# A change to a kernel

A Trainium2 kernel in raw Bass. Each change is traced through the code before it is run; then its result is given, and at the end why.

## The inputs

From the reference program:

~~~python
kernel_name = 'mk_gnn_resnorm_d4_gnn_r8_02c6bc'
~~~

The reference program's inputs, by name, type and shape:

~~~text
x: float32 [6250, 48]
src: int32 [200000]
dst: int32 [200000]
edge_attr_40: float32 [200000, 40]
edge_weight: float32 [200000]
node_type_119: int32 [6250]
node_vec: float32 [6250]
L0_gnn_w_rel1: float32 [48, 48]
L0_gnn_w_root1: float32 [48, 48]
L0_gnn_b1: float32 [48]
L0_gnn_w_rel2: float32 [48, 48]
L0_gnn_w_root2: float32 [48, 48]
L0_gnn_b2: float32 [48]
L3_gnn_W1: float32 [48, 40]
L3_gnn_b1: float32 [48]
L3_gnn_W2: float32 [48, 48]
L3_gnn_b2: float32 [48]
L3_gnn_emb: float32 [119, 32]
L3_gnn_adaptW: float32 [32, 32]
L3_gnn_gamma: float32 [48]
L3_gnn_beta: float32 [48]
~~~

## The kernel

This version passes the check below. Parts that the changes do not touch are left out, as marked.

~~~python
import concourse.bass as bass
from concourse import mybir
from contextlib import ExitStack, contextmanager
F32 = mybir.dt.float32
I32 = mybir.dt.int32
BF16 = mybir.dt.bfloat16
ALU = mybir.AluOpType
ACT = mybir.ActivationFunctionType
AX = mybir.AxisListType.X
ds = bass.ds
N_NODES, D = 6250, 48
N_EDGES = 200000
R, G, NEL = 40, 32, 119
P = 128
TILES = -(-N_NODES // P)
LAST = N_NODES - (TILES - 1) * P
PAD_NODE = TILES * P - 1
D1 = D + 1
BT = 7
BLOCKS = TILES // BT
HALF = BT * P // 2
HALVES = 2 * BLOCKS
CH = 7
CHUNKS = TILES // CH
ROW = TILES * HALF
MAT = HALVES * P * ROW
UNIT = 64
UPH = HALF // UNIT
GRP = 8
EC = 1568
GROUPS = EC // GRP
UNR = 4
QP, QG = 112, 14
QROW = QG * P
E_PAD = EC * P
EXP_BIT = 0x40000000
ADDR_MASK = 0x03FFFFFF
MAT_ROWS = MAT + GRP * P
ACC_ROWS = TILES * P + P
K_L1, A_L1 = 5, 0.8
K_L2, A_L2 = 10, 0.1
PASSES = 2 + K_L1 + K_L2
BG_PASSES = 7
BG_GRP = GROUPS // (BG_PASSES * BLOCKS)
BG_BLOCKS = BG_PASSES * BLOCKS
EPS = 1e-5
CUTOFF = 6.0
PI = 3.141592653589793
SMALL, SHRINK = 2.0 ** 50, 2.0 ** -70
SCAT = 16 * GROUPS
assert BLOCKS * BT == TILES and CHUNKS * CH == TILES and BG_GRP * BG_PASSES * BLOCKS == GROUPS
WORK = BG_GRP * GRP * D1 + 4 * GRP * G + 2 * GRP + GRP * G + 2 * GRP * P
assert UPH * UNIT == HALF and QP * QROW == E_PAD and MAT_ROWS < EXP_BIT >> 4
class Steps:
    def __init__(self, eng, sem):
        self.eng, self.sem, self.base, self.n = eng, sem, 0, 0
    def done(self, ins):
        ins.then_inc(self.sem, 1)
        self.n += 1
        self.eng.wait_ge(self.sem, self.base + self.n)
    @contextmanager
    def loop(self, end, per):
        base, n = self.base, self.n
        with self.eng.Fori(0, end) as i:
            self.base, self.n = base + n + i * per, 0
            yield i
            assert self.n == per, (self.n, per)
        self.base, self.n = base, n + end * per
def gnn_kernel(nc, x, src, dst, edge_attr, edge_weight, node_type, node_vec,
# ... lines 70 to 72 left out
    with ctx:
        def sb(name, shape, dt=F32):
            return ctx.enter_context(nc.sbuf_tensor(name, shape, dt))
        def pb(name):
            return ctx.enter_context(nc.psum_tensor(name, [P, 512], F32))
        def sem(name):
            return ctx.enter_context(nc.semaphore(name))
        def scratch(name, shape, dt=F32):
            if debug and name in debug:
                return debug[name]
            return nc.dram_tensor(name, shape, dt).ap()
        C_d = scratch("C_d", [MAT_ROWS, 1])
        W_d = scratch("W_d", [MAT_ROWS, 1])
# ... lines 86 to 90 left out
        ea_d = scratch("ea_d", [E_PAD, R])
# ... lines 92 to 99 left out
        X = sb("X", [P, TILES, D])
        B = sb("B", [P, TILES, D])
        TMP = sb("TMP", [P, TILES, D])
        ST = sb("ST", [P, 2 * HALF])
# ... lines 104 to 113 left out
        before = sb("before", [P, P], BF16)
# ... lines 115 to 123 left out
        EA = sb("EA", [P, BG_GRP, GRP, R])
# ... lines 125 to 129 left out
        need = sb("need", [1, GROUPS], I32)
# ... lines 131 to 135 left out
        IS = [sb(f"IS{u}", [P, GRP], I32) for u in range(UNR)]
        JS = [sb(f"JS{u}", [P, GRP], I32) for u in range(2)]
        VS = [sb(f"VS{u}", [P, GRP]) for u in range(UNR)]
# ... lines 139 to 146 left out
        at = 0
        def carve(words, dt=F32, of=None, rows=P):
            nonlocal at
            v = (work if of is None else of)[0:rows, at:at + words]
            at += words
            return v if dt == F32 else v.bitcast(dt)
        rng = carve(2 * QG, rows=QP).rearrange("p (k g) -> p k g", k=2)
        rngw = carve(8 * GRP, rows=GROUPS // 2).rearrange("p (k h c) -> p k h c", k=2, h=2)
        ov = carve(4 * GRP * GRP, rows=GROUPS // 2).rearrange("p (k a b) -> p k a b", k=2, a=GRP)
        pairs = carve(2 * GRP * GRP, rows=GROUPS // 2).rearrange("p (a b) -> p a b", a=GRP)
        need2 = carve(2, I32, rows=GROUPS // 2)
        meet = carve(2, rows=GROUPS // 2)
        prior_i = carve(2, I32, rows=GROUPS // 2)
        prior = carve(2, rows=GROUPS // 2)
        lane = carve(1, I32)
        zi = carve(TILES, I32)
        emb_t = carve(G, rows=NEL)
        embT = carve(NEL, rows=G)
        aW = carve(G, rows=G)
        aWT = carve(G, rows=G)
        e2 = carve(G, rows=NEL)
        W1_t = carve(R, rows=D)
        W2_t = carve(D, rows=D)
        assert at <= WORK
        stab = B[:, :, :].rearrange("p t d -> p (t d)")[:, 0:TILES * G].rearrange("p (t g) -> p t g", g=G)
        dtab = Fb[1][:, :, :].rearrange("p t d -> p (t d)")[:, 0:TILES * (G + 1)].rearrange("p (t g) -> p t g", g=G + 1)
        RT = work[0:D1, 0:BT * P]
        at = 0
        CO = carve(BG_GRP * GRP * D1).rearrange("p (q c k) -> p q c k", q=BG_GRP, c=GRP)
        GS = [carve(GRP * G).rearrange("p (c g) -> p c g", c=GRP) for _ in range(2)]
        GD = [carve(GRP * (G + 1)).rearrange("p (c g) -> p c g", c=GRP) for _ in range(2)]
        prod = carve(GRP * G).rearrange("p (c g) -> p c g", c=GRP)
        eaT = carve(GRP * P, rows=R)
        S1 = carve(GRP * P, rows=D1)
        assert at <= WORK, at
        bank = [pb(f"bank{i}") for i in range(4)]
        pair = [ctx.enter_context(nc.psum_tensor(f"pair{i}", [P, 1024], F32)) for i in range(2)]
# ... lines 184 to 188 left out
        def piece(k, as_int=False):
            return (slot_i if as_int else slot_f)[0:QP, k * QROW:(k + 1) * QROW]
        DI, SI, EW, DF, SF, TI, PI_, UF, LO, HB_, AD, KEY = range(12)
# ... lines 192 to 204 left out
        CF = [carve(GRP * D1, of=slots).rearrange("p (c k) -> p c k", c=GRP) for _ in range(2)]
        HG = [carve(GRP * D1, of=slots).rearrange("p (c k) -> p c k", c=GRP) for _ in range(2)]
        MSG = [carve(GRP * D1, of=slots).rearrange("p (c k) -> p c k", c=GRP) for _ in range(2)]
        SC = [carve(GRP * D1, of=slots).rearrange("p (c k) -> p c k", c=GRP) for _ in range(2)]
        SB_ = [carve(GRP * P, of=slots) for _ in range(2)]
        EQ = [carve(GRP * P, of=slots) for _ in range(2)]
        DB = [carve(GRP * P, of=slots) for _ in range(2)]
        PICK = [carve(GRP * P, of=slots) for _ in range(2)]
        HW = [carve(D, of=slots) for _ in range(2)]
        gam = slot_f[:, GRP * TILES * D1:GRP * TILES * D1 + D]
        bet = slot_f[:, GRP * TILES * D1 + D:GRP * TILES * D1 + 2 * D]
        assert at <= CHUNKS * CH * HALF
        accs = [slot_f[:, k * TILES * D1:(k + 1) * TILES * D1].rearrange("p (t k) -> p t k", t=TILES) for k in range(GRP)]
        s_blank = sem("s_blank")
        s_zero = sem("s_zero")
        s_edges = sem("s_edges")
        s_nodes = sem("s_nodes")
        s_w = sem("s_w")
        s_const = sem("s_const")
        s_Czero = sem("s_Czero")
        s_Wzero = sem("s_Wzero")
        s_scr = sem("s_scr")
        s_lists = sem("s_lists")
        s_tr = sem("s_tr")
        s_tr_act = sem("s_tr_act")
        s_tr_dve = sem("s_tr_dve")
        s_keyd = sem("s_keyd")
        s_rng = sem("s_rng")
        s_rngd = sem("s_rngd")
        s_rngb = sem("s_rngb")
        s_need = sem("s_need")
        s_needd = sem("s_needd")
        s_needl = sem("s_needl")
        s_parts = sem("s_parts")
        s_kb = [sem(f"s_kb{u}") for u in range(2)]
        s_cmp = [sem(f"s_cmp{u}") for u in range(2)]
        s_eq = sem("s_eq")
        s_dd = sem("s_dd")
        s_rdy = sem("s_rdy")
        s_sent = sem("s_sent")
        s_arg = sem("s_arg")
        s_sin = sem("s_sin")
        s_idx = sem("s_idx")
        s_sc = [sem(f"s_sc{k}") for k in range(GRP)]
        s_e2 = sem("s_e2")
        s_e2o = sem("s_e2o")
# ... lines 251 to 278 left out
        s_cf = [sem(f"s_cf{u}") for u in range(2)]
        s_hw = [sem(f"s_hw{u}") for u in range(2)]
        s_pick = sem("s_pick")
        s_picked = sem("s_picked")
        s_rows = sem("s_rows")
        s_hg = [sem(f"s_hg{u}") for u in range(2)]
        s_whole = sem("s_whole")
        s_span = sem("s_span")
        s_msg = sem("s_msg")
        s_sm = sem("s_sm")
        s_smo = sem("s_smo")
        s_acc = sem("s_acc")
        s_gb = sem("s_gb")
        s_y = sem("s_y")
        s_pool = sem("s_pool")
        s_dve = sem("s_dve")
        s_out = sem("s_out")
        s_fence = [sem(f"s_fence{n}") for n in range(2)]
        SCRATCH_DMAS = GRP + 2
        ZEROED = 16 * (BLOCKS + 1)
        FIRST_L2 = 2 + K_L1
        def settle(eng, n):
            eng.sem_inc(s_fence[n], 1)
        block = ctx.enter_context(nc.Block())
        PLAN = [(0, 0, "conv1", False, None, 1), (1, 1, "conv2", True, None, 1),
                (2, 0, "l1", False, None, K_L1 // 2), (1 + K_L1, 0, "l1", True, None, 1),
                (FIRST_L2, 1, "l2", False, 0, BG_PASSES // 2),
                (FIRST_L2 + BG_PASSES - 1, 1, "l2", False, BG_PASSES - 1, 1)]
        PLAN += [(p, p % 2, "l2", p == PASSES - 1, None, 1) for p in range(FIRST_L2 + BG_PASSES, PASSES)]
        def beside_block(beside, j):
            return beside * BLOCKS + j
        def beside_groups(beside, j):
            return (beside * BLOCKS + j) * BG_GRP
        def per_block(kind, beside):
            return (kind == "l1") + (0 if beside is None else 4 * BG_GRP)
        @block.sync
        def _(sp):
            for c in range(CHUNKS):
                sp.sem_inc(s_used[c], 1)
            def load_list(t, a):
                sp.dma_start(t[0:QP - 1, :], a[0:(QP - 1) * QROW].rearrange("(q n) -> q n", n=QROW)).then_inc(s_edges, 16)
                sp.dma_start(t[QP - 1:QP, 0:N_EDGES - (QP - 1) * QROW],
                             a[(QP - 1) * QROW:N_EDGES].rearrange("(q n) -> q n", q=1)).then_inc(s_edges, 16)
            def load_nodes(t, a):
                full = (TILES - 1) * P
                if len(a.shape) == 2:
                    sp.dma_start(t[:, 0:TILES - 1, :], a[0:full, :].rearrange("(t p) d -> p t d", p=P)).then_inc(s_nodes, 16)
                    sp.dma_start(t[0:LAST, TILES - 1, :], a[full:N_NODES, :]).then_inc(s_nodes, 16)
                else:
                    sp.dma_start(t[:, 0:TILES - 1], a[0:full].rearrange("(t p) -> p t", p=P),
                                 allow_slow_non_contiguous=True).then_inc(s_nodes, 16)
                    sp.dma_start(t[0:LAST, TILES - 1:TILES], a[full:N_NODES].rearrange("(p o) -> p o", o=1),
                                 allow_slow_non_contiguous=True).then_inc(s_nodes, 16)
            def load_w(t, a):
                sp.dma_start(t, a).then_inc(s_w, 16)
            row = lambda a: a.rearrange("(o n) -> o n", o=1)
            sp.wait_ge(s_blank, 1)
            load_list(piece(DI, True), dst)
# ... lines 337 to 373 left out
            sp.wait_ge(s_needd, 16)
            sp.dma_start(need[0:1, :], need_d.rearrange("(q n) -> q n", q=1)).then_inc(s_needl, 16)
            sp.wait_ge(s_gat, 16 * 2 * TILES)
            sp.wait_ge(s_nodes, 96)
            sp.dma_start(stab_d.rearrange("(t p) g -> p t g", p=P), stab).then_inc(s_tab, 16)
            sp.dma_start(dtab_d.rearrange("(t p) g -> p t g", p=P), dtab).then_inc(s_tab, 16)
# ... lines 380 to 390 left out
            def one_pass(p, parity, kind, last, beside):
                mat = W_d if kind == "l2" else C_d
                halves = mat[0:MAT, :].rearrange("(h p n) o -> h p (n o)", h=HALVES, p=P)
                with sp.Fori(0, BLOCKS) as j:
                    b = p * BLOCKS + j
                    if beside is not None:
                        k = beside * BLOCKS + j
                    def load_ea(q):
                        sp.wait_ge(s_A, k * BG_GRP + q + 1)
                        sp.dma_start(EA[:, q, :, :], ea_d[ds((k * BG_GRP + q) * (GRP * P), GRP * P), :]
                                     .rearrange("(c p) r -> p c r", p=P)).then_inc(s_ea[q], 16)
                    for h in range(2):
# ... lines 403 to 405 left out
                        if beside is not None and h == 1:
                            sp.wait_ge(s_coef, k * BG_GRP + 2)
                            sp.dma_start(coef_d[ds(k, 1), :, :].rearrange("o p n -> (o p) n"),
                                         CO.rearrange("p q c k -> p (q c k)")).then_inc(s_cod, 16)
                        for c in range(CHUNKS):
# ... lines 411 to 413 left out
                            sp.dma_start(slots[:, c * CH * HALF:(c + 1) * CH * HALF],
                                         halves[ds(2 * j + h, 1), :, c * CH * HALF:(c + 1) * CH * HALF].rearrange("o p n -> (o p) n"))\
                                .then_inc(s_load[c], 16)
            sp.wait_ge(s_idx, 1)
            for k in range(GRP):
                sp.wait_ge(s_sc[k], SCAT)
            for p_, par, kind, last, beside, count in PLAN:
                if p_ == FIRST_L2:
                    for k in range(GRP):
                        sp.wait_ge(s_sc[k], 2 * SCAT)
                    sp.wait_ge(s_scr, 16 * SCRATCH_DMAS)
                    sp.wait_ge(s_blank, 2)
                if count == 1:
# ... lines 427 to 439 left out
            with sp.Fori(0, GROUPS // BG_GRP) as i:
                for q in range(BG_GRP):
                    u = q % 2
                    first_node = sp.value_load(base_i[0:1, ds(i * BG_GRP + q, 1)], min_val=0, max_val=(TILES - 1) * P)
                    sp.wait_ge(s_msg, i * BG_GRP + q + 1)
                    sp.dma_start(DB[u], dstf_d[ds((i * BG_GRP + q) * (GRP * P), GRP * P)].partition_broadcast(P)).then_inc(s_cf[u], 16)
                    sp.dma_start(HW[u], h_d[ds(first_node, P), :]).then_inc(s_hw[u], 16)
                    sp.dma_start(CF[u], coef_d[ds(i + 1, 1), :, q * GRP * D1:(q + 1) * GRP * D1]
                                 .rearrange("o p (c k) -> (o p) c k", c=GRP)).then_inc(s_cf[u], 16)
                    sp.dma_start(SB_[u], srcf_d[ds((i * BG_GRP + q) * (GRP * P), GRP * P)].partition_broadcast(P)).then_inc(s_cf[u], 16)
            for k in range(GRP):
                sp.wait_ge(s_sc[k], 3 * SCAT)
            for k in range(GRP):
                sp.dma_start(accs[k], acc_d[k][0:TILES * P, :].rearrange("(t p) k -> p t k", p=P)).then_inc(s_acc, 16)
            sp.dma_start(gam, gamma.partition_broadcast(P)).then_inc(s_gb, 16)
            sp.dma_start(bet, beta.partition_broadcast(P)).then_inc(s_gb, 16)
            sp.wait_ge(s_y, 1)
            full = (TILES - 1) * P
            sp.dma_start(out[0:full, :].rearrange("(t p) d -> p t d", p=P), X[:, 0:TILES - 1, :]).then_inc(s_out, 16)
            sp.dma_start(out[full:N_NODES, :], X[0:LAST, TILES - 1, :]).then_inc(s_out, 16)
            sp.wait_ge(s_out, 32)
            sp.wait_ge(s_Czero, ZEROED)
            sp.wait_ge(s_Wzero, ZEROED)
            sp.wait_ge(s_tab, 32)
            sp.wait_ge(s_hd, 16)
            sp.wait_ge(s_e2d, 16)
        @block.gpsimd
        def _(g):
            st = Steps(g, s_pool)
            st.done(g.memset(ident[:, :], 0.0))
            st.done(g.affine_select(out=ident[:, :], in_=ident[:, :], compare_op=ALU.not_equal, fill=1.0,
                                    base=0, pattern=[[-1, P]], channel_multiplier=1))
            for s in stack:
                st.done(g.memset(s[:, :], 0.0))
                for base in (0, -P // 2):
                    st.done(g.affine_select(out=s[:, :], in_=s[:, :], compare_op=ALU.not_equal, fill=1.0,
                                            base=base, pattern=[[-1, D1]], channel_multiplier=1))
            st.done(g.memset(before[:, :], 1.0))
            st.done(g.affine_select(out=before[:, :], in_=before[:, :], compare_op=ALU.is_gt, fill=0.0,
                                    base=0, pattern=[[1, P]], channel_multiplier=-1))
            st.done(g.memset(ones_bf[:, :], 1.0))
            st.done(g.memset(half_pi[:, :], PI / 2))
            st.done(g.memset(pairs, 1.0))
            pairs4 = pairs.rearrange("p k (j c) -> p k j c", j=2)
            st.done(g.affine_select(out=pairs4, in_=pairs4, compare_op=ALU.not_equal, fill=0.0, base=0,
                                    pattern=[[1, GRP], [0, 2], [-1, GRP]], channel_multiplier=0))
            st.done(g.iota(spare[:, :], pattern=[[P, GRP]], base=MAT, channel_multiplier=1))
            st.done(g.iota(lane, pattern=[[0, 1]], base=TILES * P, channel_multiplier=1))
            st.done(g.iota(prior_i, pattern=[[1, 2]], base=-1, channel_multiplier=2))
            st.done(g.tensor_copy(prior, prior_i))
            g.tensor_copy(lanef[:, :], lane).then_inc(s_const, 1)
            def gather(to, table, index):
                return g.indirect_dma_start(out=to, out_offset=None, in_=table, in_offset=bass.IndirectOffsetOnAxis(ap=index, axis=0))
            g.wait_ge(s_nodes, 96)
            g.wait_ge(s_e2d, 16)
            for t in range(TILES):
                gather(stab[:, t, :], emb[:, :], zi[:, t:t + 1]).then_inc(s_gat, 16)
                gather(dtab[:, t, 0:G], e2_d[:, :], zi[:, t:t + 1]).then_inc(s_gat, 16)
            slot_free, sent, landed_reg = (g.alloc_register(n) for n in ("slot_free", "sent", "landed"))
            def scatter(mat, zeroed, first, prepare, static_wait):
                g.wait_ge(zeroed, ZEROED)
                def send(k, q):
                    g.indirect_dma_start(out=mat[:, :], out_offset=bass.IndirectOffsetOnAxis(ap=IS[q][:, k:k + 1], axis=0),
                                         in_=VS[q][:, k:k + 1], in_offset=None, compute_op=ALU.add).then_inc(s_sc[k], 16)
                for r in range(UNR):
                    prepare(r, r)
                    for k in range(GRP):
                        send(k, r)
                        g.wait_ge(s_sc[k], first + 16 * (r + 1))
                    g.sem_inc(s_sent, 1)
                with st.loop(GROUPS // UNR - 1, UNR * prepare.steps) as i:
                    for q in range(UNR):
                        r = UNR * i + (UNR + q)
                        landed = g.value_load(need[0:1, ds(r, 1)], min_val=16, max_val=SCAT)
                        prepare(r, q)
                        g.reg_mov(slot_free, 16 * r + first)
                        g.reg_mov(sent, landed + (first + 16))
                        g.reg_mov(landed_reg, landed + first)
                        g.wait_ge(*static_wait)
                        for k in range(1, GRP):
                            g.wait_ge(s_sc[k], landed_reg)
                        for k in range(GRP):
                            if k:
                                g.wait_ge(*static_wait)
                            g.wait_ge(s_sc[k], slot_free)
                            if k:
                                g.wait_ge(s_sc[k - 1], sent)
                            send(k, q)
                        g.sem_inc(s_sent, 1)
                for k in range(GRP):
                    g.wait_ge(s_sc[k], first + SCAT)
            def counted(r, q):
                g.wait_ge(s_rdy, r + 3)
            counted.steps = 0
            def weighed(r, q):
                by_slot = lambda t: t.rearrange("p (k n) -> p k n", k=GRP)[:, :, ds(r, 1)].squeeze(2)
                st.done(g.tensor_copy(IS[q][:, :], by_slot(idx)))
                st.done(g.tensor_copy(VS[q][:, :], by_slot(wsum[:, :])))
            weighed.steps = 2
            g.wait_ge(s_needl, 16)
            scatter(C_d, s_Czero, 0, counted, (s_needl, 16))
            g.wait_ge(s_idx, 1)
            scatter(W_d, s_Wzero, SCAT, weighed, (s_needl, 16))
            def cols(t, n):
                return t[:, ds(n * GRP, GRP)]
            g.wait_ge(s_tab, 32)
            g.wait_ge(s_blank, 2)
            rows_free = g.alloc_register("rows_free")
            def gather_rows(n, u, use):
                if not (isinstance(use, int) and use == 0):
                    g.reg_mov(slot_free, 256 * use)
                    g.reg_mov(rows_free, n + 1)
                    g.wait_ge(s_ga[u], slot_free)
                    g.wait_ge(s_coef, rows_free)
                    settle(g, 0)
# ... lines 555 to 567 left out
            def scatter_msg(n, u):
                st.done(g.tensor_copy(IS[u][:, :], cols(sidx, n)))
                g.reg_mov(slot_free, 16 * n + 2 * SCAT)
                g.reg_mov(rows_free, n + 3)
                for k in range(GRP):
                    g.wait_ge(s_idx, 1)
                    g.wait_ge(s_sc[k], slot_free)
                    if k == 0:
                        g.wait_ge(s_smo, rows_free)
                    g.indirect_dma_start(out=acc_d[k][:, :], out_offset=bass.IndirectOffsetOnAxis(ap=IS[u][:, k:k + 1], axis=0),
                                         in_=SC[u][:, k, :], in_offset=None, compute_op=ALU.add).then_inc(s_sc[k], 16)
            def gather_h(n, u):
                g.reg_mov(slot_free, n + 1)
                g.wait_ge(s_rows, slot_free)
                settle(g, 0)
                st.done(g.tensor_copy(JS[u][:, :], cols(dstT, n)))
                settle(g, 0)
                for c in range(GRP):
                    gather(HG[u][:, c, 0:D], h_d[:, :], JS[u][:, c:c + 1]).then_inc(s_hg[u], 16)
            g.wait_ge(s_hd, 16)
            g.wait_ge(s_free, 1)
            wide = g.value_load(wide_i[0:1, 0:1], min_val=0, max_val=1)
            steps = st.base, st.n
            with g.If(wide > 0):
                with st.loop(GROUPS // 2, 4) as i:
                    for u in range(2):
                        gather_h(2 * i + u, u)
                        g.reg_mov(slot_free, 128 * i + 128)
                        g.wait_ge(s_hg[u], slot_free)
                        g.sem_inc(s_whole, 1)
                        scatter_msg(2 * i + u, u)
            with g.Else():
                st.base, st.n = steps
                g.sem_inc(s_whole, GROUPS)
                with st.loop(GROUPS // 2, 2) as i:
                    for u in range(2):
                        scatter_msg(2 * i + u, u)
            for k in range(GRP):
                g.wait_ge(s_sc[k], 3 * SCAT)
        @block.scalar
        def _(act):
            act.sem_inc(s_evA, 2)
            act.sem_inc(s_Ao, 1)
            act.sem_inc(s_smo, 2)
            act.wait_ge(s_zero, 1)
            zero = TMP[:, :, :].rearrange("p t d -> p (t d)")
            def clear(mat, s):
                zw = 2 * HALF
                zn = MAT // P // zw // BLOCKS
                act.dma_start(mat[MAT:MAT_ROWS, :].rearrange("(p k) o -> p (k o)", k=GRP), zero[:, 0:GRP]).then_inc(s, 16)
                rows = mat[0:MAT, :].rearrange("(p a n) o -> p a (n o)", p=P, n=zw)
                for n in range(BLOCKS):
                    act.dma_start(rows[:, n * zn:(n + 1) * zn, :], zero[:, 0:zw].unsqueeze(1).to_broadcast([P, zn, zw])).then_inc(s, 16)
            clear(C_d, s_Czero)
            for gq in range(QG):
                act.wait_ge(s_tr, gq + 1)
                for k, t in enumerate((keyT, srcT)):
                    ins = act.copy(t[:, :].rearrange("p (q g) -> p q g", g=QG)[:, :, gq], bank[gq % 2][:, k * QP:(k + 1) * QP])
                ins.then_inc(s_tr_act, 1)
            for n, (to, frm) in enumerate(((embT, bank[4][0:G, 0:NEL]), (aWT, bank[5][0:G, 0:G]),
                                           (W1T[:, :], bank[6][0:R, 0:D]), (W2b[0:D, :], bank[7][0:D, 0:D]),
                                           (e2, bank[4][0:NEL, 0:G]))):
                act.wait_ge(s_e2, n + 1)
                act.copy(to, frm).then_inc(s_e2o, 1)
            clear(W_d, s_Wzero)
            for k in range(GRP):
                act.dma_start(acc_d[k].rearrange("(p a n) d -> p a (n d)", p=P, a=2),
                              zero[:, 0:ACC_ROWS * D1 // P // 2].unsqueeze(1).to_broadcast([P, 2, ACC_ROWS * D1 // P // 2])).then_inc(s_scr, 16)
            n_pad = (E_PAD - N_EDGES) * R // P
            act.dma_start(ea_d[N_EDGES:E_PAD, :].rearrange("e r -> (e r)").rearrange("(p n) -> p n", p=P), zero[:, 0:n_pad]).then_inc(s_scr, 16)
            act.dma_start(ea_d[0:N_EDGES, :].rearrange("(p e) r -> p (e r)", p=64), edge_attr.rearrange("(p e) r -> p (e r)", p=64)).then_inc(s_scr, 16)
            act.wait_ge(s_arg, 1)
            act.activation(ewT[:, :], ewT[:, :], ACT.Sin, bias=half_pi[:, :], scale=-PI / CUTOFF).then_inc(s_sin, 1)
            def root():
                for blk in range(BLOCKS):
                    root.n += 1
                    act.wait_ge(s_rt, root.n)
                    if root.n > 1:
                        act.wait_ge(s_rm, root.n - 1)
                    act.copy(RT[0:D, :], pair[0][0:D, 0:BT * P]).then_inc(s_rta, 1)
            root.n = 0
            def sqrt(a):
                sqrt.n += 1
                act.wait_ge(s_var, sqrt.n)
                act.activation(a[:, :], a[:, :], ACT.Sqrt).then_inc(s_sd, 1)
            sqrt.n = 0
            def one_pass(p, parity, kind, last, beside):
                with act.Fori(0, BLOCKS) as j:
                    b = p * BLOCKS + j
                    def hidden(q, what):
                        n = beside_groups(beside, j) + q
                        if what == "ea":
                            act.wait_ge(s_A, n + (1 + BG_GRP))
                            act.copy(eaT, pair[0][0:R, :]).then_inc(s_Ao, 1)
                        else:
                            act.wait_ge(s_B, n + 1)
                            act.activation(S1[0:D, :], pair[1][0:D, :], ACT.Silu, bias=eb1_t[:, :]).then_inc(s_Bo, 1)
# ... lines 665 to 686 left out
            with act.Fori(0, GROUPS // 2) as i:
                for u in range(2):
# ... lines 689 to 693 left out
                    for k in range(GRP):
                        act.wait_ge(s_sc[k], 16 * n + (2 * SCAT - 16))
                    act.copy(SC[u].rearrange("p c k -> p (c k)"), bank[u][:, 0:GRP * D1]).then_inc(s_smo, 1)
            sqrt(var)
            sqrt(var)
        @block.tensor
        def _(pe):
            pe.sem_inc(s_dd, 2)
            pe.sem_inc(s_join, 1)
            pe.sem_inc(s_A, BG_GRP)
            pe.sem_inc(s_sm, 2)
            pe.wait_ge(s_const, 1)
            pe.wait_ge(s_lists, 1)
            for gq in range(QG):
# ... lines 708 to 713 left out
                last.then_inc(s_tr, 1)
            pe.wait_ge(s_w, 16 * 14)
            nc.tensor.transpose(bank[4][0:G, 0:NEL], emb_t, ident[0:NEL, 0:NEL]).then_inc(s_e2, 1)
            nc.tensor.transpose(bank[5][0:G, 0:G], aW, ident[0:G, 0:G]).then_inc(s_e2, 1)
# ... lines 718 to 723 left out
            with pe.Fori(0, GROUPS // 2) as i:
                for u in range(2):
                    r = 2 * i + u
                    pe.wait_ge(s_eq, r + 1)
                    pe.wait_ge(s_rdy, r + 1)
                    settle(pe, 1)
                    for k in range(GRP):
# ... lines 731 to 736 left out
            def root(k):
                for blk in range(BLOCKS):
                    root.n += 1
                    pe.wait_ge(s_f, BLOCKS * k + blk + 1)
                    if root.n > 1:
                        pe.wait_ge(s_rta, root.n - 1)
                    for t in range(BT):
                        last = nc.tensor.transpose(pair[0][0:D, t * P:(t + 1) * P], Fb[k][:, blk * BT + t, 0:D], ident[:, :])
                    last.then_inc(s_rt, 1)
                    pe.wait_ge(s_rta, root.n)
                    pe.wait_ge(s_rb, root.n)
                    for t in range(BT):
                        last = nc.tensor.matmul(bank[6][:, t * D:(t + 1) * D], RT[:, t * P:(t + 1) * P], w_root[:, k, :], start=True, stop=True)
                    last.then_inc(s_rm, 1)
            root.n = 0
            def one_pass(p, parity, kind, last, beside):
                join_with = stack[{"conv1": 0, "conv2": 1}.get(kind, 2)]
                with pe.Fori(0, BLOCKS) as j:
# ... lines 755 to 776 left out
                    for h in range(2):
                        pe.wait_ge(s_evA, 2 * b + (h + 1))
                        pe.wait_ge(s_evD, 2 * b + (h + 1))
                        for c in range(CHUNKS):
# ... lines 781 to 783 left out
                            pe.wait_ge(s_load[c], 32 * b + 16 * (h + 1))
                            pe.wait_ge(s_f, p * BLOCKS + (c + 1))
                            settle(pe, 1)
                            for t in range(c * CH, (c + 1) * CH):
# ... lines 788 to 797 left out
                    ins.then_inc(s_join, 1)
            pe.wait_ge(s_rdy, GROUPS + 2)
            root(0)
            for p_, par, kind, last, beside, count in PLAN:
# ... lines 802 to 824 left out
        def _(v):
# ... lines 826 to 843 left out
            v.memset(piece(SI, True), PAD_NODE).then_inc(s_blank, 1)
            v.wait_ge(s_edges, 96)
            I = lambda k: piece(k, True)
            v.tensor_copy(piece(SF), I(SI))
# ... lines 848 to 889 left out
            def by_chunk(t, n):
                return t[:, ds(n * GRP, GRP)].unsqueeze(2).to_broadcast([P, GRP, P])
# ... lines 892 to 894 left out
            def compare(r, u, use):
                v.wait_ge(s_kb[u], 32 * use + 32)
                v.wait_ge(s_dd, r + 1)
                wide = lambda t: by_slot(t[:, :], r).to_broadcast([P, GRP, P])
                v.tensor_tensor(cube(eqk[u]), cube(keyB[u]), wide(keyT), ALU.is_equal)
                v.tensor_tensor(cube(eqs), cube(srcB[u]), wide(srcT), ALU.is_equal).then_inc(s_cmp[u], 1)
                v.wait_ge(s_cmp[u], use + 2)
                v.tensor_tensor(cube(eqk_before[u]), cube(eqk[u]), before_all, ALU.mult)
                v.tensor_tensor(cube(eqs_before[u]), cube(eqs), before_all, ALU.mult).then_inc(s_eq, 1)
                v.wait_ge(s_eq, r + 1)
            def conclude(r, u, q):
                v.wait_ge(s_dd, r + 3)
                v.wait_ge(s_sent, r + 1)
                sums = bank[4 + u][:, 0:GRP * 6].rearrange("p (k s) -> p k s", s=6)
                at = lambda t: by_slot(t, r).squeeze(2)
# ... lines 910 to 917 left out
                v.tensor_reduce(at(wsum[:, :]), sums[:, :, 0:3], AX, ALU.add)
                v.tensor_copy(VS[q][:, :], sums[:, :, 3]).then_inc(s_rdy, 1)
                v.wait_ge(s_rdy, r + 3)
            compare(0, 0, 0)
            with st.loop(GROUPS // UNR - 1, 2 * UNR) as i:
# ... lines 923 to 945 left out
            bc = lambda t: t[:, :].unsqueeze(2).to_broadcast([P, TILES, D])
            v.wait_ge(s_nodes, 96)
            v.wait_ge(s_tab, 32)
            v.memset(Fb[1][:, :, :], 1.0)
# ... lines 950 to 952 left out
            def root(k):
                for blk in range(BLOCKS):
                    root.n += 1
                    v.wait_ge(s_rm, root.n)
                    o = B[:, blk * BT:(blk + 1) * BT, :]
                    rows = bank[6][:, 0:BT * D].rearrange("p (t d) -> p t d", d=D)
                    if k == 0:
                        v.tensor_copy(o, rows).then_inc(s_rb, 1)
                    else:
                        v.tensor_tensor(o, rows, X[:, blk * BT:(blk + 1) * BT, :], ALU.add).then_inc(s_rb, 1)
                v.wait_ge(s_rb, root.n + 1)
            root.n = 0
            def sqrt_done():
                sqrt_done.n += 1
                v.wait_ge(s_sd, sqrt_done.n)
# ... lines 968 to 986 left out
            def one_pass(p, parity, kind, last, beside):
                fc, fn = Fb[parity], Fb[1 - parity]
                with st.loop(BLOCKS, per_block(kind, beside) + (kind == "l1" and last)) as j:
                    b = p * BLOCKS + j
                    def coefficients(q):
                        n = beside_groups(beside, j) + q
                        u = q % 2
                        v.wait_ge(s_ga[u], 256 * (beside_block(beside, j) * (BG_GRP // 2) + q // 2) + 256)
                        v.tensor_tensor(cwm[:, :], ewT[:, ds(n * GRP, GRP)], GD[u][:, :, G], ALU.mult)
                        st.done(v.tensor_tensor(prod, GS[u], GD[u][:, :, 0:G], ALU.mult))
                        st.done(v.tensor_reduce(adapt[:, :], prod, AX, ALU.add))
# ... lines 998 to 1000 left out
                        ga = bank[3][:, 0:GRP * D].rearrange("p (c d) -> p c d", d=D)
                        st.done(v.tensor_tensor(CO[:, q, :, 0:D], ga, adapt[:, :].unsqueeze(2).to_broadcast([P, GRP, D]), ALU.add))
                        st.done(v.tensor_copy(CO[:, q, :, D], GD[u][:, :, G]))
                        v.tensor_tensor(CO[:, q, :, 0:D], CO[:, q, :, 0:D], cwm[:, :].unsqueeze(2).to_broadcast([P, GRP, D]), ALU.mult).then_inc(s_coef, 1)
                        v.wait_ge(s_coef, n + 3)
                    for h in range(2):
# ... lines 1007 to 1013 left out
                    jv = joined[:, 0:BT * D1].rearrange("p (t k) -> p t k", k=D1)
                    tiles = ds(j * BT, BT)
                    if kind == "conv1":
                        v.tensor_copy(deg[:, tiles], jv[:, :, D])
# ... lines 1018 to 1021 left out
                        v.tensor_tensor(TMP[:, tiles, :], jv[:, :, 0:D], B[:, tiles, :], ALU.add).then_inc(s_joinrd, 1)
                    elif kind == "l1":
                        v.tensor_tensor(fn[:, tiles, 0:D], jv[:, :, 0:D], fc[:, tiles, 0:D], ALU.add).then_inc(s_joinrd, 1)
                        v.wait_ge(s_joinrd, b + 2)
                        st.done(v.tensor_tensor(fn[:, tiles, 0:D], fn[:, tiles, 0:D], acoef[:, tiles].unsqueeze(2).to_broadcast([P, BT, D]), ALU.mult))
                        ins = v.tensor_tensor(fn[:, tiles, 0:D], fn[:, tiles, 0:D], B[:, tiles, :], ALU.add)
                        if last:
                            st.done(ins)
                        else:
                            ins.then_inc(s_f, 1)
                    else:
                        v.scalar_tensor_tensor(fn[:, tiles, 0:D], jv[:, :, 0:D], 1.0 - A_L2, B[:, tiles, :], ALU.mult, ALU.add).then_inc(s_joinrd, 1)
                        if not last:
                            v.wait_ge(s_joinrd, b + 2)
                            v.sem_inc(s_f, 1)
            root(0)
            for p_, par, kind, last, beside, count in PLAN:
                if kind == "conv2":
                    v.wait_ge(s_Czero, ZEROED)
                    v.wait_ge(s_Wzero, ZEROED)
                    v.wait_ge(s_scr, 16 * SCRATCH_DMAS)
                if p_ == FIRST_L2:
                    v.wait_ge(s_rm, 2 * BLOCKS)
                    v.memset(S1, 1.0)
                    v.memset(CO, 0.0).then_inc(s_blank, 1)
                if count == 1:
                    one_pass(p_, par, kind, last, beside)
                else:
                    with st.loop(count, 2 * BLOCKS * per_block(kind, beside)) as i:
                        one_pass(p_ + 2 * i, par, kind, False, None if beside is None else beside + 2 * i)
                        one_pass(p_ + 1 + 2 * i, 1 - par, kind, False, None if beside is None else beside + 1 + 2 * i)
                fn = Fb[1 - par]
                if p_ == 0:
                    root(1)
                if not last:
                    continue
                v.wait_ge(s_joinrd, (p_ + 1) * BLOCKS + 1)
                if kind == "conv2":
                    layernorm(X[:, :, :])
# ... lines 1061 to 1073 left out
                else:
                    st.done(v.tensor_tensor(TMP[:, :, :], feats(fn), X[:, :, :], ALU.add))
                    layernorm(X[:, :, :])
                    v.sem_inc(s_h, 1)
                    continue
                v.sem_inc(s_f, BLOCKS)
            for u in range(2):
                ins = v.memset(HG[u][:, :, D], 1.0)
            ins.then_inc(s_free, 1)
            with v.Fori(0, GROUPS // 2) as i:
                for u in range(2):
                    n = 2 * i + u
                    v.wait_ge(s_cf[u], 48 * i + 48)
                    v.tensor_tensor(cube(PICK[u]), cube(DB[u]), window[:, ds(n, 1)].unsqueeze(2).to_broadcast([P, GRP, P]), ALU.is_equal).then_inc(s_pick, 1)
                    v.wait_ge(s_sm, n + 1)
                    v.tensor_tensor(cube(EQ[u]), cube(SB_[u]), by_chunk(srcT, n), ALU.is_equal)
# ... lines 1090 to 1103 left out
            v.wait_ge(s_gb, 32)
            wide = lambda t: t.unsqueeze(1).to_broadcast([P, TILES, D])
            st.done(v.tensor_tensor(TMP[:, :, :], TMP[:, :, :], wide(gam), ALU.mult))
            st.done(v.tensor_tensor(TMP[:, :, :], TMP[:, :, :], wide(bet), ALU.add))
            st.done(v.tensor_tensor(TMP[:, :, :], TMP[:, :, :], X[:, :, :], ALU.add))
            layernorm(X[:, :, :])
            v.sem_inc(s_y, 1)
_INS = ['x', 'src', 'dst', 'edge_attr_40', 'edge_weight', 'node_type_119', 'node_vec',
        'L0_gnn_w_rel1', 'L0_gnn_w_root1', 'L0_gnn_b1', 'L0_gnn_w_rel2', 'L0_gnn_w_root2', 'L0_gnn_b2',
        'L3_gnn_W1', 'L3_gnn_b1', 'L3_gnn_W2', 'L3_gnn_b2', 'L3_gnn_emb', 'L3_gnn_adaptW', 'L3_gnn_gamma', 'L3_gnn_beta']
_OUTS = [((N_NODES, D), 'float32')]
def kernel(**inputs):
# ... lines 1116 to 1121 left out
    for name in _INS:
        a = _np.ascontiguousarray(inputs[name])
        arrays[f"in_{name}"] = a
        args.append(nc.dram_tensor(f"in_{name}", a.shape, _mybir.dt.from_np(a.dtype), kind="ExternalInput").ap())
    for i, (shape, dtype) in enumerate(_OUTS):
        dt = _mybir.dt.from_np(_np.dtype(dtype))
        args.append(nc.dram_tensor(f"out_{i}", shape, dt, kind="ExternalOutput").ap())
# ... lines 1129 to 1132 left out
~~~

## The check

Each version is built for the chip and then run in the instruction-level simulator with its race detector on. The run must end, and the outputs must be finite and agree with the reference within bounds. A version can fail by a data race, a semaphore race, a deadlock, NaN or inf, wrong values, a read of memory that it has not written, or a refusal by the build. The simulator fills memory that was never written with NaN and refuses most reads of bytes that still belong to an earlier tile.

## Change 1, to the kernel above

~~~diff
--- before.py
+++ after.py
@@ -294,8 +294,10 @@
         s_dve = sem("s_dve")
         s_out = sem("s_out")
         s_fence = [sem(f"s_fence{n}") for n in range(2)]
-        SCRATCH_DMAS = GRP + 2
-        ZEROED = 16 * (BLOCKS + 1)
+        ZERO_PIECES, EA_PIECES = 49, 25
+        PACED = ZERO_PIECES + GRP + EA_PIECES
+        SCRATCH_DMAS = GRP + 1 + EA_PIECES
+        ZEROED = 16 * (ZERO_PIECES + 1)
         FIRST_L2 = 2 + K_L1
         def settle(eng, n):
             eng.sem_inc(s_fence[n], 1)
@@ -501,31 +503,34 @@
                 def send(k, q):
                     g.indirect_dma_start(out=mat[:, :], out_offset=bass.IndirectOffsetOnAxis(ap=IS[q][:, k:k + 1], axis=0),
                                          in_=VS[q][:, k:k + 1], in_offset=None, compute_op=ALU.add).then_inc(s_sc[k], 16)
-                for r in range(UNR):
+                def one_round(r, q):
+                    landed = g.value_load(need[0:1, ds(r, 1)], min_val=16, max_val=SCAT)
+                    prepare(r, q)
+                    g.reg_mov(slot_free, 16 * r + first)
+                    g.reg_mov(sent, landed + (first + 16))
+                    g.reg_mov(landed_reg, landed + first)
+                    g.wait_ge(*static_wait)
+                    for k in range(1, GRP):
+                        g.wait_ge(s_sc[k], landed_reg)
+                    for k in range(GRP):
+                        if k:
+                            g.wait_ge(*static_wait)
+                        g.wait_ge(s_sc[k], slot_free)
+                        if k:
+                            g.wait_ge(s_sc[k - 1], sent)
+                        send(k, q)
+                    g.sem_inc(s_sent, 1)
+                for r in range(2):
                     prepare(r, r)
                     for k in range(GRP):
                         send(k, r)
                         g.wait_ge(s_sc[k], first + 16 * (r + 1))
                     g.sem_inc(s_sent, 1)
+                for r in range(2, UNR):
+                    one_round(r, r)
                 with st.loop(GROUPS // UNR - 1, UNR * prepare.steps) as i:
                     for q in range(UNR):
-                        r = UNR * i + (UNR + q)
-                        landed = g.value_load(need[0:1, ds(r, 1)], min_val=16, max_val=SCAT)
-                        prepare(r, q)
-                        g.reg_mov(slot_free, 16 * r + first)
-                        g.reg_mov(sent, landed + (first + 16))
-                        g.reg_mov(landed_reg, landed + first)
-                        g.wait_ge(*static_wait)
-                        for k in range(1, GRP):
-                            g.wait_ge(s_sc[k], landed_reg)
-                        for k in range(GRP):
-                            if k:
-                                g.wait_ge(*static_wait)
-                            g.wait_ge(s_sc[k], slot_free)
-                            if k:
-                                g.wait_ge(s_sc[k - 1], sent)
-                            send(k, q)
-                        g.sem_inc(s_sent, 1)
+                        one_round(UNR * i + (UNR + q), q)
                 for k in range(GRP):
                     g.wait_ge(s_sc[k], first + SCAT)
             def counted(r, q):
@@ -611,14 +616,20 @@
             act.sem_inc(s_smo, 2)
             act.wait_ge(s_zero, 1)
             zero = TMP[:, :, :].rearrange("p t d -> p (t d)")
-            def clear(mat, s):
+            def clear(mat, s, first, end):
+                if first == 0:
+                    act.dma_start(mat[MAT:MAT_ROWS, :].rearrange("(p k) o -> p (k o)", k=GRP), zero[:, 0:GRP]).then_inc(s, 16)
                 zw = 2 * HALF
-                zn = MAT // P // zw // BLOCKS
-                act.dma_start(mat[MAT:MAT_ROWS, :].rearrange("(p k) o -> p (k o)", k=GRP), zero[:, 0:GRP]).then_inc(s, 16)
+                zn = MAT // P // zw // ZERO_PIECES
                 rows = mat[0:MAT, :].rearrange("(p a n) o -> p a (n o)", p=P, n=zw)
-                for n in range(BLOCKS):
+                for n in range(first, end):
+                    if n >= 2:
+                        act.wait_ge(s, 16 * n)
                     act.dma_start(rows[:, n * zn:(n + 1) * zn, :], zero[:, 0:zw].unsqueeze(1).to_broadcast([P, zn, zw])).then_inc(s, 16)
-            clear(C_d, s_Czero)
+            act.wait_ge(s_edges, 96)
+            act.wait_ge(s_nodes, 96)
+            act.wait_ge(s_w, 16 * 14)
+            clear(C_d, s_Czero, 0, 4)
             for gq in range(QG):
                 act.wait_ge(s_tr, gq + 1)
                 for k, t in enumerate((keyT, srcT)):
@@ -629,13 +640,24 @@
                                            (e2, bank[4][0:NEL, 0:G]))):
                 act.wait_ge(s_e2, n + 1)
                 act.copy(to, frm).then_inc(s_e2o, 1)
-            clear(W_d, s_Wzero)
+            clear(C_d, s_Czero, 4, ZERO_PIECES)
+            def pace():
+                pace.n += 1
+                act.wait_ge(s_rdy, pace.n * GROUPS // PACED + 2)
+            pace.n = 0
+            for n in range(ZERO_PIECES):
+                pace()
+                clear(W_d, s_Wzero, n, n + 1)
             for k in range(GRP):
+                pace()
                 act.dma_start(acc_d[k].rearrange("(p a n) d -> p a (n d)", p=P, a=2),
                               zero[:, 0:ACC_ROWS * D1 // P // 2].unsqueeze(1).to_broadcast([P, 2, ACC_ROWS * D1 // P // 2])).then_inc(s_scr, 16)
             n_pad = (E_PAD - N_EDGES) * R // P
             act.dma_start(ea_d[N_EDGES:E_PAD, :].rearrange("e r -> (e r)").rearrange("(p n) -> p n", p=P), zero[:, 0:n_pad]).then_inc(s_scr, 16)
-            act.dma_start(ea_d[0:N_EDGES, :].rearrange("(p e) r -> p (e r)", p=64), edge_attr.rearrange("(p e) r -> p (e r)", p=64)).then_inc(s_scr, 16)
+            by_part = lambda a: a.rearrange("(p k e) r -> p k (e r)", p=64, k=EA_PIECES)
+            for k in range(EA_PIECES):
+                pace()
+                act.dma_start(by_part(ea_d[0:N_EDGES, :])[:, k, :], by_part(edge_attr)[:, k, :]).then_inc(s_scr, 16)
             act.wait_ge(s_arg, 1)
             act.activation(ewT[:, :], ewT[:, :], ACT.Sin, bias=half_pi[:, :], scale=-PI / CUTOFF).then_inc(s_sin, 1)
             def root():
~~~

### Trace

1. The hunks in order.
 - Constants: ZERO_PIECES = 49, EA_PIECES = 25, PACED, SCRATCH_DMAS and ZEROED. These set the totals waited for on `s_Czero`, `s_Wzero` and `s_scr`.
 - `scatter` on gpsimd: the round body becomes `one_round`. Rounds 2 and 3 leave the fully waited prologue. It touches `need`, `IS`, `VS`, `s_sc[k]` and `s_sent`.
 - `clear` on scalar: a range `first, end`, smaller pieces, and a new `act.wait_ge(s, 16 * n)` for n >= 2.
 - New waits on `s_edges`, `s_nodes` and `s_w` before the first clear. C is cleared in two parts, 0..3 and 4..48.
 - `pace()`: waits on `s_rdy` before each W piece, each acc clear and each edge_attr piece. The edge_attr copy becomes 25 DMAs.

2. Do the smaller pieces cover the matrix? TILES = 49, HALF = 448, ROW = 21952, and MAT = 14*128*21952 = 39337984. MAT/P = 307328, and 307328/896 = 343 rows of `zw`. 343/49 = 7, so `zn` = 7. Piece 0 covers 0:7, piece 24 covers 168:175 and piece 48 covers 336:343. The tail goes out once, under `first == 0`. Each matrix gets 50 DMAs, 800 counts, and ZEROED = 16*50 = 800. Coverage and total agree.

3. Does `s_scr` reach its total? There are 8 acc clears, 1 pad and 25 edge pieces, which is 34. SCRATCH_DMAS = 8+1+25 = 34, so 544 is reached. 200000 edges = 64*25*125, so `by_part` divides exactly, giving 5000 contiguous words per run and disjoint pieces. sync waits for the total before FIRST_L2, and vector waits for it at conv2. The edge copy is DRAM to DRAM, legal for the scalar queue.

4. Is the source `zero` (TMP) overwritten while the later pieces read it? Vector waits for both ZEROED totals and `s_scr` at `kind == "conv2"`. The printed TMP write in `one_pass` belongs to a branch partly left out, so its exact kind is not visible. The later TMP writes follow these waits.

5. Is `need` valid for rounds 2 and 3? `prior_i` is iota with base -1, channel multiplier 2 and pattern [1,2], so it is r-1 for r = 2p+k. Round 0 gives -1, round 1 gives 0 and round 2 gives 1. If it is scaled by 16 (those lines are left out), round 2 has at least 16, which fits `min_val=16`; that explains `range(2)`. All of `need` is loaded before scatter through `g.wait_ge(s_needl, 16)`.

6. Round 2 of C by hand: slot_free = 32, and landed is 16 or 32. Each lane has 32 counts issued. Rounds 0 and 1 ended with `wait_ge(s_sc[k], 16*(r+1))`, so both waits are met already. With landed = 16, sent = 32 and lanes overlap; with 32, sent = 48 and each lane waits for the one before. Round 3: slot_free = 48, so lane k has no more than one DMA in flight. Round 4 in the loop follows the same pattern. For W, first = 3136 shifts every value equally. The last round is 195, with slot_free 3120 plus first, and the final wait is first + 3136.

7. Are `IS` and `VS` reused too early, now that rounds 2 and 3 are not drained? `weighed(6, 2)` writes IS[2]. Round 3 waited for 48 on every lane, which is round 2 complete, and round 6 comes later on the same engine. Round 7 writes IS[3], and round 4 waited for 64. For C, vector writes VS behind `v.wait_ge(s_sent, r + 1)`. The initial count of `s_sent` is not printed, so that distance is not settled here; the steady loop uses the same spacing.

8. Step counts: `weighed` calls `st.done` twice, and the prologue still makes four calls before `st.loop`. `UNR * prepare.steps` = 8 matches the four in the body.

9. Can the new scalar waits deadlock? `s_edges` gets three lists of two DMAs, 96. `s_nodes` 96 and `s_w` 224 are values that other engines await too. Some sync lines are left out; nothing printed makes these loads depend on scalar. The transposes into `bank[gq % 2]` only wait longer.

10. Can `pace` deadlock? PACED = 49+8+25 = 82. The first wait is 1*196//82 + 2 = 4, the 41st is 98+2 = 100, and the 82nd is 196+2 = 198. The final `s_rdy` is 198, the value tensor awaits as `GROUPS + 2`. Vector's progress depends on `s_sent`, hence on C's scatter, whose 50 clears all go out before the first `pace()`. The W scatter comes after the C scatter, so nothing holds `s_rdy` back on W. The Sin now follows `s_rdy` 198; an `s_sin` wait inside the duplicate loop would hang, but the printed use of `ewT` in `coefficients` comes later. No printed cycle appears.

11. What can satisfy the new `act.wait_ge(s, 16 * n)`? At n = 2, the DMAs issued on `s_Czero` are the tail, piece 0 and piece 1: 48 possible counts, with a wait for 32. No earlier wait on this semaphore separates them. The value 32 can come from tail plus piece 0, from pieces 0 and 1, or from parts of all three, because each DMA posts its counts from up to 16 engines that finish independently. The Trainium skill (DMA: Bandwidth & Descriptors) states that completion is not FIFO per issuing engine, and that two DMAs in flight sharing one semaphore let a later one fill the count awaited for an earlier one.

12. Does anything close that? At n = 3 the wait is 48 with 64 issued; at n = 48 it is 768 with 784 issued. The wait always falls one DMA short of the issued total, so the ambiguity repeats on every piece. It repeats on `s_Wzero` too, as `pace()` waits on `s_rdy`, which says nothing of these DMAs. No data relies on the partial wait, since pieces are disjoint and `zero` is only read, so values stay right. Yet the wait itself can be met by different, unordered increments. The printed DMA waits elsewhere ask for the full issued count, or split a stream into `s_load[c]`, `s_sc[k]` or `s_cf[u]` and issue the next round's DMAs on such a semaphore only after the last round's are known to have landed, so that this does not arise.

13. Weighing. Coverage, totals, scatter rounds and pacing close on the printed lines. The fault that stands is the throttle wait in `clear`, present on every schedule and first met at piece 2 of C, before any scatter. It harms no value, so the outcome turns on the detector judging the wait rather than the data. The forecast is a semaphore race on `s_Czero`; the remaining doubt is whether DMAs of one queue are taken as ordered.

Verdict before the run: it fails with a semaphore race (chance of passing: 36 in 100).

### Result

The version failed with a semaphore race.

~~~text
SemaphoreRace: Activation (I-3825) waits for semaphore $106 s_Czero >= 32, which can be met by Activation (I-3821) (incremented it to 16), Activation (I-3822) (incremented it to 32) and also by Activation (I-3822) (incremented it to 32), Activation (I-3823) (incremented it to 48): on hardware the wait may pass after either.
~~~

## Trying a fix

Steps 11 and 12 found this fault: `s_Czero >= 32` is piece 2's throttle, and I-3821, I-3822 and I-3823 are the tail, piece 0 and piece 1. The repair must await all `16 * (n + 1)` issued counts; the shared line also mends `s_Wzero`.

~~~diff
--- before.py
+++ after.py
@@ -625,5 +625,5 @@
                 for n in range(first, end):
                     if n >= 2:
-                        act.wait_ge(s, 16 * n)
+                        act.wait_ge(s, 16 * (n + 1))
                     act.dma_start(rows[:, n * zn:(n + 1) * zn, :], zero[:, 0:zw].unsqueeze(1).to_broadcast([P, zn, zw])).then_inc(s, 16)
             act.wait_ge(s_edges, 96)
~~~

Before piece n the tail and n pieces are issued, 16 * (n + 1) counts, so the wait needs every one: 48 at piece 2, 784 at piece 48. The second call for C starts at piece 4 with 80 issued and 80 awaited. Totals stay 800, and every awaited DMA is already issued, so no deadlock arises here. Only one piece is now in flight after the first two. A second fault in the undrained rounds 2 and 3 or in `pace` could still show. Chance of passing: 85 in 100.

The patched version passed the check.

The run confirms that the race is gone and that rounds 2 and 3 and `pace` pass as written; the patched version was not run on a chip. The patch adds more order than needed: from piece 2 on each piece waits for all earlier copies, giving up an overlap of two pieces. "must await all `16 * (n + 1)` issued counts" holds only while one semaphore carries the stream; separate semaphores would also do.

## Why change 1 failed

The deciding rule comes from the message and the Trainium skill (DMA: Bandwidth & Descriptors): completion is not FIFO per issuing engine, so copies in flight on one semaphore can fill each other's count. Before the change `clear` had no wait between its copies, and the printed consumers asked for the full `ZEROED`.

On a chip the early pass would only loosen the throttle: pieces are disjoint, `zero` is only read, and the printed consumers wait for the full 800.

The trace in hindsight. The forecast was right. Step 11 decided it, and step 12 showed that nothing closes it. The result settles the doubt in step 13 about one queue: the checker does not take the increments of these copies on one semaphore as ordered. Step 5's scaling of `need`, step 4's TMP write, step 7's `s_sent` start, step 9's list count and step 10's `s_sin` rest partly on left-out lines. The patched version keeps all of that code, and its pass supports those closings in the simulator only.

To carry over. When a wait is added to throttle a stream of DMAs on one semaphore, compare its value with all counts issued on that semaphore so far; if it is lower, the copies beyond it can meet it, unless they were issued only after the counted copies were known to have landed. Either the wait asks for the full issued count, which leaves nothing in flight past it, or a copy that was issued while the counted ones were still in flight, and that may stay in flight past the wait, needs a semaphore other than the one the wait reads.
